# Audio tower: finish the expert gating, result and store one pipeline step earlier, with the loop unroll factor named as a constant

A Trainium2 kernel in raw Bass, reviewed for correctness before it was run.

## The reference

~~~python
import numpy as np
import jax
import jax.numpy as jnp
def _softmax(x, axis=-1):
    return jax.nn.softmax(x, axis=axis)
def _gelu(x):
    return jax.nn.gelu(x, approximate=True)
def _silu(x):
    return jax.nn.silu(x)
def _sigmoid(x):
    return jax.nn.sigmoid(x)
def _layernorm(x, axis=-1, eps=1e-05):
    m = jnp.mean(x, axis=axis, keepdims=True)
    v = jnp.var(x, axis=axis, keepdims=True)
    return (x - m) / jnp.sqrt(v + eps)
def _scatter_add(tgt, idx, src, axis=0):
    return tgt.at[idx].add(src)
def _segment_sum(src, seg, n):
    return jax.ops.segment_sum(src, seg, n)
kernel_name = 'mk_audio_tower_d1_tok_aud1d1024_r4_9935ac'
def setup_inputs(seed: int=0):
    np.random.seed(seed)
    _w = jnp.asarray
    def _rec_inputs():
        import jax
        import jax.numpy as jnp
        _rk = jax.random.key(seed)
        x = -0.000392918 + 0.999932 * jax.random.normal(jax.random.fold_in(_rk, 1), (64, 4000), jnp.float32)
        return x
    x = _rec_inputs()
    def _L0_tok_setup():
        import jax, jax.numpy as jnp
        import numpy as np
        FRAME_SIZE = 256
        HOP_LENGTH = 64
        HIDDEN_DIM = 256
        BATCH = 32
        SIGNAL_LEN = 131072
        key = jax.random.key(seed)
        k1, k2 = jax.random.split(key)
        audio = jax.random.normal(k1, (BATCH, SIGNAL_LEN), dtype=jnp.float32)
        W = jax.random.normal(k2, (FRAME_SIZE, HIDDEN_DIM), dtype=jnp.float32) * 0.02
        b = jnp.zeros((HIDDEN_DIM,), dtype=jnp.float32)
        return {'audio': audio, 'W': W, 'b': b}
    _L0_tok_all = _L0_tok_setup()
    _L0_tok_in = {k: v for k, v in _L0_tok_all.items() if k in ('W', 'b')}
    del _L0_tok_all
    def _L0_attn_setup():
        import jax, jax.numpy as jnp
        import numpy as np
        from math import sqrt
        EMBED = 256
        HEADS = 16
        key = jax.random.key(seed)
        k1, k2, k3, k4, k5 = jax.random.split(key, 5)
        x = jax.random.normal(k1, (2, 512, EMBED), dtype=jnp.float32)
        s = 1.0 / sqrt(EMBED)
        W_qkv = jax.random.normal(k2, (EMBED, 3 * EMBED), dtype=jnp.float32) * s
        b_qkv = jax.random.normal(k3, (3 * EMBED,), dtype=jnp.float32) * 0.01
        W_out = jax.random.normal(k4, (EMBED, EMBED), dtype=jnp.float32) * s
        b_out = jax.random.normal(k5, (EMBED,), dtype=jnp.float32) * 0.01
        return {'x': x, 'W_qkv': W_qkv, 'b_qkv': b_qkv, 'W_out': W_out, 'b_out': b_out}
    _L0_attn_all = _L0_attn_setup()
    _L0_attn_in = {k: v for k, v in _L0_attn_all.items() if k in ('W_qkv', 'b_qkv', 'W_out', 'b_out')}
    del _L0_attn_all
    def _L0_ffn_setup():
        import jax, jax.numpy as jnp
        import numpy as np
        EXPERT_NUM = 8
        CAPACITY = 100
        key = jax.random.key(seed)
        k1, k2, k3 = jax.random.split(key, 3)
        B, S, H, E = (8, 512, 256, EXPERT_NUM)
        x = jax.random.normal(k1, (B, S, H), dtype=jnp.float32)
        w_gate = jax.random.normal(k2, (H, E), dtype=jnp.float32) * 0.02
        w_expert = jax.random.normal(k3, (H, H), dtype=jnp.float32) * 0.02
        b_expert = jnp.zeros((H,), dtype=jnp.float32)
        return {'x': x, 'w_gate': w_gate, 'w_expert': w_expert, 'b_expert': b_expert}
    _L0_ffn_all = _L0_ffn_setup()
    _L0_ffn_in = {k: v for k, v in _L0_ffn_all.items() if k in ('w_gate', 'w_expert', 'b_expert')}
    del _L0_ffn_all
    return {'x': x, 'L0_tok_W': _L0_tok_in['W'], 'L0_tok_b': _L0_tok_in['b'], 'L0_attn_W_qkv': _L0_attn_in['W_qkv'], 'L0_attn_b_qkv': _L0_attn_in['b_qkv'], 'L0_attn_W_out': _L0_attn_in['W_out'], 'L0_attn_b_out': _L0_attn_in['b_out'], 'L0_ffn_w_gate': _L0_ffn_in['w_gate'], 'L0_ffn_w_expert': _L0_ffn_in['w_expert'], 'L0_ffn_b_expert': _L0_ffn_in['b_expert']}
def reference(x, L0_tok_W, L0_tok_b, L0_attn_W_qkv, L0_attn_b_qkv, L0_attn_W_out, L0_attn_b_out, L0_ffn_w_gate, L0_ffn_w_expert, L0_ffn_b_expert):
    import jax
    import jax.numpy as jnp
    def _L0_tok_ref(audio, W, b):
        import jax, jax.numpy as jnp
        import numpy as np
        FRAME_SIZE = 256
        HOP_LENGTH = 64
        HIDDEN_DIM = 256
        BATCH = 32
        SIGNAL_LEN = 131072
        signal_length = audio.shape[1]
        num_frames = (signal_length - FRAME_SIZE) // HOP_LENGTH + 1
        indices = jnp.arange(FRAME_SIZE)[None, :] + jnp.arange(num_frames)[:, None] * HOP_LENGTH
        frames = audio[:, indices]
        window = jnp.hanning(FRAME_SIZE).astype(audio.dtype)
        frames = frames * window[None, None, :]
        out = jnp.einsum('bnf,fh->bnh', frames, W) + b
        return out
    def _L0_attn_ref(x, W_qkv, b_qkv, W_out, b_out):
        import jax, jax.numpy as jnp
        import numpy as np
        from math import sqrt
        EMBED = 256
        HEADS = 16
        B, N, E = x.shape
        H = HEADS
        d = E // H
        qkv = x @ W_qkv + b_qkv
        q, k, v = jnp.split(qkv, 3, axis=2)
        q = q.reshape(B, N, H, d)
        k = k.reshape(B, N, H, d)
        v = v.reshape(B, N, H, d)
        energy = jnp.einsum('bqhe,bkhe->bqhk', q, k)
        attn = jax.nn.softmax(energy, axis=-1) / sqrt(E)
        out = jnp.einsum('bihv,bvhd->bihd', attn, v)
        out = out.reshape(B, N, E)
        return out @ W_out + b_out
    def _L0_ffn_ref(x, w_gate, w_expert, b_expert):
        import jax, jax.numpy as jnp
        import numpy as np
        EXPERT_NUM = 8
        CAPACITY = 100
        B, S, H = x.shape
        E, C = (EXPERT_NUM, CAPACITY)
        hs = x.reshape(-1, H)
        logits = hs @ w_gate
        probs = jax.nn.softmax(logits, axis=1)
        best = jnp.argmax(probs, axis=1)
        mask = jax.nn.one_hot(best, E, dtype=jnp.int32)
        gate = jnp.sum(probs * mask.astype(probs.dtype), axis=1)
        locations = jnp.cumsum(mask, axis=0) - 1
        mask = mask * (locations < C).astype(jnp.int32)
        loc_sum = jnp.sum(locations * mask, axis=1)
        new_gates = gate[:, None] * mask.astype(probs.dtype)
        loc_oh = jax.nn.one_hot(loc_sum, C, dtype=probs.dtype)
        combine = new_gates[:, :, None] * loc_oh[:, None, :]
        dispatch = (combine != 0).astype(hs.dtype)
        dispatched = jnp.einsum('tec,th->ech', dispatch, hs).reshape(E * C, H)
        expert_out = dispatched @ w_expert + b_expert
        combined = combine.reshape(-1, E * C) @ expert_out
        return combined.reshape(B, S, H)
    h = _L0_tok_ref(x, L0_tok_W, L0_tok_b)
    h = h + _L0_attn_ref(_layernorm(h, axis=-1), L0_attn_W_qkv, L0_attn_b_qkv, L0_attn_W_out, L0_attn_b_out)
    h = h + _L0_ffn_ref(_layernorm(h, axis=-1), L0_ffn_w_gate, L0_ffn_w_expert, L0_ffn_b_expert)
    return h
_drawn_inputs = setup_inputs
def setup_inputs(seed=0):
    import zlib
    import numpy as np
    out = dict(_drawn_inputs(seed))
    spreads = {'L0_tok_b': (0.0, 0.1), 'L0_ffn_b_expert': (0.0, 0.1)}
    factors = {'L0_attn_b_qkv': 7.913}
    for name, (base, spread) in spreads.items():
        noise = np.random.default_rng([zlib.crc32(name.encode()), seed]).standard_normal(out[name].shape)
        drawn = base * np.exp(spread * noise) if base else spread * noise
        out[name] = jnp.asarray(drawn.astype(out[name].dtype))
    for name, factor in factors.items():
        out[name] = (out[name] * factor).astype(out[name].dtype)
    return out
~~~

## The kernel before

This version passed the check below.

~~~python
from contextlib import ExitStack
import concourse.bass as bass
from concourse import mybir
F32 = mybir.dt.float32
BF16 = mybir.dt.bfloat16
ALU = mybir.AluOpType
ACT = mybir.ActivationFunctionType
AX = mybir.AxisListType
BATCH, SAMPLES = 64, 4000
FRAME, HOP, HID = 256, 64, 256
HEADS, HD = 16, 16
EXPERTS, CAPACITY = 8, 100
TOK = (SAMPLES - FRAME) // HOP + 1
BLOCKS = TOK + 2
PAIRS = BATCH // 2
HALF = 64
P = 128
KC = HID // P
HG = HEADS // KC
HP = HEADS // 2
EPS = 1e-5
class Pair:
    def __init__(self, i, c):
        self.static = isinstance(i, int)
        self.i, self.c = i, c
        self.n = 2 * i + c
        self.par = c % 2
        self.half = i + c // 2
    def exists(self):
        return not self.static or 0 <= self.n < PAIRS
    def __add__(self, k):
        return Pair(self.i, self.c + k)
    def __sub__(self, k):
        return Pair(self.i, self.c - k)
LOOP_FROM, LOOP_TO = 6, PAIRS - 6
FIRST_STEP, LAST_STEP = -6, PAIRS + 2
def steps(eng, step):
    for t in range(FIRST_STEP, LOOP_FROM):
        step(Pair(0, t))
    with eng.Fori(0, (LOOP_TO - LOOP_FROM) // 2) as i:
        step(Pair(i, LOOP_FROM))
        step(Pair(i, LOOP_FROM + 1))
    for t in range(LOOP_TO, LAST_STEP + 1):
        step(Pair(0, t))
def after(eng, sem, pair, each=1):
    if pair.exists():
        eng.wait_ge(sem, (pair.n + 1) * each)
def after_latest(eng, *events):
    for sem, pair, each in events:
        if pair.exists():
            after(eng, sem, pair, each)
            return
def after_dma(eng, sems, pair, count):
    if pair.exists():
        eng.wait_ge(sems[pair.par], (pair.half + 1) * 16 * count)
def audio_tower(nc, x, tok_w, tok_b, w_qkv, b_qkv, w_out, b_out, w_gate, w_expert, b_expert,
                window, ident_in, order_in, out):
    with ExitStack() as ctx:
        def sb(name, shape, dt=F32):
            return ctx.enter_context(nc.sbuf_tensor(name, shape, dt))
        def ps(name, shape, dt=F32):
            return ctx.enter_context(nc.psum_tensor(name, shape, dt))
        def sem(name):
            return ctx.enter_context(nc.semaphore(name))
        ident = sb("ident", [P, P])
        order_f = sb("order_f", [P, 2 * P + EXPERTS])
        order = sb("order", [P, 2 * P], BF16)
        rank = order_f[:, 2 * P:2 * P + EXPERTS]
        win = sb("win", [P, KC])
        wtok = sb("wtok", [P, KC, HID])
        wqkv = sb("wqkv", [P, KC, 3 * HID])
        wout = sb("wout", [P, KC, HID])
        wffn = sb("wffn", [P, KC, HID + EXPERTS])
        tokb = sb("tokb", [P, HID])
        expb = sb("expb", [P, HID])
        outb = sb("outb", [P, HID])
        qkvb = sb("qkvb", [P, 3 * KC])
        qkb, vb = qkvb[:, 0:2 * KC], qkvb[:, 2 * KC:3 * KC]
        vb_wide = sb("vb_wide", [P, KC, P])
        sums_of = sb("sums_of", [P, 2 * HD])
        eps = sb("eps", [P, 1])
        half_exp = sb("half_exp", [P, 1])
        blk = [sb(f"blk{j}", [P, P]) for j in range(2)]
        blkT = [sb(f"blkT{j}", [P, P + 4]) for j in range(2)]
        h = [sb(f"h{j}", [P, HID]) for j in range(2)]
        xn = [sb(f"xn{j}", [P, HID]) for j in range(2)]
        xnT = [sb(f"xnT{j}", [P, KC, P]) for j in range(2)]
        qk = [sb(f"qk{j}", [P, 2 * KC, P]) for j in range(2)]
        kdiag = [sb(f"kdiag{j}", [P, KC * 2, HG, TOK]) for j in range(2)]
        vdiag = [sb(f"vdiag{j}", [P, 2, HP, 2 * HD]) for j in range(2)]
        top = [sb(f"top{j}", [P, HEADS]) for j in range(2)]
        shifted = [sb(f"shifted{j}", [P, HEADS, TOK]) for j in range(2)]
        prob = [sb(f"prob{j}", [P, HEADS, HALF]) for j in range(2)]
        probT = [sb(f"probT{j}", [P, HP, P]) for j in range(2)]
        rsum = [sb(f"rsum{j}", [P, KC, P]) for j in range(2)]
        attT = [sb(f"attT{j}", [P, KC, P]) for j in range(2)]
        h2 = [sb(f"h2_{j}", [P, HID]) for j in range(2)]
        xn2 = [sb(f"xn2_{j}", [P, HID]) for j in range(2)]
        xn2T = [sb(f"xn2T{j}", [P, KC, P]) for j in range(2)]
        y_raw = [sb(f"y_raw{j}", [P, HID + EXPERTS]) for j in range(2)]
        y = [sb(f"y{j}", [P, HID]) for j in range(2)]
        res = [sb(f"res{j}", [P, HID]) for j in range(2)]
        stat = [[sb(f"stat{l}_{j}", [P, 6]) for j in range(2)] for l in range(2)]
        mv = [[sb(f"mv{l}_{j}", [P, 2]) for j in range(2)] for l in range(2)]
        veps = [[sb(f"veps{l}_{j}", [P, 1]) for j in range(2)] for l in range(2)]
        rstd = [[sb(f"rstd{l}_{j}", [P, 1]) for j in range(2)] for l in range(2)]
        resid = sb("resid", [P, PAIRS * HID])
        gtop = [sb(f"gtop{j}", [P, 1]) for j in range(2)]
        glog = [sb(f"glog{j}", [P, EXPERTS]) for j in range(2)]
        gexp = [sb(f"gexp{j}", [P, EXPERTS]) for j in range(2)]
        gsum = [sb(f"gsum{j}", [P, 1]) for j in range(2)]
        gate = [sb(f"gate{j}", [P, 1]) for j in range(2)]
        ghit = [sb(f"ghit{j}", [P, EXPERTS]) for j in range(2)]
        gbest = [sb(f"gbest{j}", [P, 1]) for j in range(2)]
        mask = [sb(f"mask{j}", [P, EXPERTS], BF16) for j in range(2)]
        place = [sb(f"place{j}", [P, EXPERTS]) for j in range(2)]
        keep8 = [sb(f"keep8_{j}", [P, EXPERTS]) for j in range(2)]
        kept = [sb(f"kept{j}", [P, 1]) for j in range(2)]
        weight = [sb(f"weight{j}", [P, 1]) for j in range(2)]
        carry = sb("carry", [P, EXPERTS])
        ps_s = ps("ps_s", [P, KC, 512])
        ps_pT = ps("ps_pT", [P, HP, P])
        ps_qk = ps("ps_qk", [P, 2 * KC, P])
        ps_t = ps("ps_t", [P, 512])
        ps_p = ps("ps_p", [P, 512])
        ps_o = ps("ps_o", [P, 2, KC, P])
        s_w_tok = sem("s_w_tok")
        s_w_qkv = sem("s_w_qkv")
        s_w_out = sem("s_w_out")
        s_w_ffn = sem("s_w_ffn")
        s_blocks = [sem(f"s_blocks{j}") for j in range(2)]
        s_kdiag = [sem(f"s_kdiag{j}") for j in range(2)]
        s_stored = [sem(f"s_stored{j}") for j in range(2)]
        s_zeroed = sem("s_zeroed")
        s_wtok = sem("s_wtok")
        s_order = sem("s_order")
        s_vb_wide = sem("s_vb_wide")
        s_vb_mm = sem("s_vb_mm")
        s_outb = sem("s_outb")
        blkT_done = sem("blkT_done")
        tok_done = sem("tok_done")
        xnT_done = sem("xnT_done")
        qk_done = sem("qk_done")
        v_done = sem("v_done")
        score_done = sem("score_done")
        pT_done = sem("pT_done")
        pv_done = sem("pv_done")
        out_done = sem("out_done")
        xn2T_done = sem("xn2T_done")
        ffn_done = sem("ffn_done")
        count_done = sem("count_done")
        blkT_ready = sem("blkT_ready")
        xnT_ready = sem("xnT_ready")
        v_ready = sem("v_ready")
        prob_ready = sem("prob_ready")
        pT_ready = sem("pT_ready")
        xn2T_ready = sem("xn2T_ready")
        gsum_ready = sem("gsum_ready")
        qk_ready = sem("qk_ready")
        y_raw_ready = sem("y_raw_ready")
        h_ready = sem("h_ready")
        stat_ready = [sem(f"stat_ready{l}") for l in range(2)]
        mv_ready = [sem(f"mv_ready{l}") for l in range(2)]
        xn_ready = sem("xn_ready")
        top_ready = sem("top_ready")
        shifted_ready = sem("shifted_ready")
        rsum_ready = sem("rsum_ready")
        att_ready = sem("att_ready")
        h2_ready = sem("h2_ready")
        xn2_ready = sem("xn2_ready")
        gtop_ready = sem("gtop_ready")
        glog_ready = sem("glog_ready")
        ghit_ready = sem("ghit_ready")
        gbest_ready = sem("gbest_ready")
        mask_ready = sem("mask_ready")
        gate_ready = sem("gate_ready")
        place_ready = sem("place_ready")
        kept_ready = sem("kept_ready")
        weight_ready = sem("weight_ready")
        carry_ready = sem("carry_ready")
        res_ready = sem("res_ready")
        veps_ready = [sem(f"veps_ready{l}") for l in range(2)]
        rstd_ready = [sem(f"rstd_ready{l}") for l in range(2)]
        resid_ready = sem("resid_ready")
        y_ready = sem("y_ready")
        block = ctx.enter_context(nc.Block())
        def row(v):
            return bass.AP(tensor=v.tensor, offset=v.offset, ap=[[0, P], [1, v.shape[0]]])
        @block.sync
        def _(sp):
            loads = [
                (s_w_tok, wtok[:], tok_w.rearrange("(c p) n -> p c n", p=P)),
                (s_w_tok, ident[:], ident_in),
                (s_w_tok, win[:], window),
                (s_w_tok, tokb[:], row(tok_b)),
                (s_w_qkv, wqkv[:], w_qkv.rearrange("(c p) n -> p c n", p=P)),
                (s_w_qkv, qkvb[:], b_qkv),
                (s_w_out, wout[:], w_out.rearrange("(c p) n -> p c n", p=P)),
                (s_w_out, outb[:], row(b_out)),
                (s_w_ffn, wffn[:, :, 0:HID], w_expert.rearrange("(c p) n -> p c n", p=P)),
                (s_w_ffn, wffn[:, :, HID:], w_gate.rearrange("(c p) n -> p c n", p=P)),
                (s_w_ffn, expb[:], row(b_expert)),
                (s_w_ffn, order_f[:], order_in),
            ]
            def load_blocks(u):
                after(sp, blkT_done, u - 2)
                for b in range(2):
                    src = x[0:1, 0:P]
                    src = bass.AP(tensor=src.tensor, offset=(2 * u.n + b) * SAMPLES, ap=[[HOP, BLOCKS], [1, P]])
                    sp.dma_start(blk[u.par][HALF * b:HALF * b + BLOCKS, :], src).then_inc(s_blocks[u.par], 16)
            def spread_k(u):
                after(sp, qk_ready, u, 2 * KC)
                after(sp, score_done, u - 2, KC)
                for hh in range(HG):
                    rows = slice(HD * hh, HD * hh + HD)
                    src = qk[u.par][rows, KC:2 * KC, :].rearrange("p c (b n) -> p (c b) n", b=2)[:, :, 0:TOK]
                    sp.dma_start(kdiag[u.par][rows, :, hh, :], src).then_inc(s_kdiag[u.par], 16)
            def store(u):
                after(sp, res_ready, u)
                for b in range(2):
                    dst = bass.AP(tensor=out.tensor, offset=(2 * u.n + b) * TOK * HID, ap=[[HID, TOK], [1, HID]])
                    sp.dma_start(dst, res[u.par][HALF * b:HALF * b + TOK, :]).then_inc(s_stored[u.par], 16)
            sp.wait_ge(s_zeroed, 1)
            first = True
            def step(t):
                nonlocal first
                if (t - 3).exists():
                    store(t - 3)
                if (t + 2).exists():
                    if t.static and t.n == -2:
                        sp.wait_ge(s_zeroed, 2)
                    spread_k(t + 2)
                if (t + 6).exists():
                    load_blocks(t + 6)
                if first:
                    for landed, dst, src in loads:
                        sp.dma_start(dst, src).then_inc(landed, 16)
                    first = False
            steps(sp, step)
            for j in range(2):
                sp.wait_ge(s_stored[j], PAIRS // 2 * 2 * 16)
        @block.gpsimd
        def _(pool):
            for t_ in blk:
                last = nc.gpsimd.memset(t_[:], 0.0)
            last.then_inc(s_zeroed, 1)
            for t_ in kdiag:
                last = nc.gpsimd.memset(t_[:], 0.0)
            last.then_inc(s_zeroed, 1)
            nc.gpsimd.memset(eps[:], EPS)
            nc.gpsimd.memset(half_exp[:], -0.5)
            for t_ in blkT + vdiag + prob + [carry, sums_of]:
                last = nc.gpsimd.memset(t_[:], 0.0)
            last.then_inc(s_zeroed, 1)
            pool.wait_ge(s_zeroed, 3)
            def inverse_deviation(l, u):
                after(pool, mv_ready[l], u)
                nc.gpsimd.tensor_tensor(veps[l][u.par][:], mv[l][u.par][:, 1:2], eps[:], ALU.add).then_inc(veps_ready[l], 1)
                after(pool, veps_ready[l], u)
                nc.gpsimd.tensor_tensor(rstd[l][u.par][:], veps[l][u.par][:], half_exp[:], ALU.pow).then_inc(rstd_ready[l], 1)
            def attention_residual(u):
                if u.static and u.n == 0:
                    pool.wait_ge(s_outb, 1)
                after(pool, h_ready, u)
                nc.gpsimd.tensor_tensor(resid[:, bass.ds(u.n * HID, HID)], h[u.par][:], outb[:], ALU.add).then_inc(resid_ready, 1)
            def expert_bias(u):
                after(pool, y_raw_ready, u)
                after(pool, res_ready, u - 2)
                nc.gpsimd.tensor_tensor(y[u.par][:], y_raw[u.par][:, 0:HID], expb[:], ALU.add).then_inc(y_ready, 1)
            def step(t):
                if (t - 2).exists():
                    expert_bias(t - 2)
                if (t - 1).exists():
                    inverse_deviation(1, t - 1)
                if (t + 3).exists():
                    inverse_deviation(0, t + 3)
                    attention_residual(t + 3)
            steps(pool, step)
        @block.scalar
        def _(act):
            act.wait_ge(s_zeroed, 3)
            def transposed_xn2(u):
                after(act, xn2T_done, u)
                after(act, ffn_done, u - 2)
                nc.scalar.copy(xn2T[u.par][:], ps_t[:, 0:HID]).then_inc(xn2T_ready, 1)
            def exponentials(u):
                after(act, shifted_ready, u, KC)
                after(act, pT_done, u - 2, KC)
                nc.scalar.activation(prob[u.par][:, :, 0:TOK], shifted[u.par][:], ACT.Exp).then_inc(prob_ready, 1)
            def values(u):
                after(act, v_done, u)
                after(act, pv_done, u - 2)
                for r in range(2):
                    rows = slice(HALF * r, HALF * r + HALF)
                    nc.scalar.copy(vdiag[u.par][rows, :, :, HD * r:HD * r + HD],
                                   ps_t[rows, 0:HID].rearrange("k (b p d) -> k b p d", b=2, d=HD)).then_inc(v_ready, 1)
            def queries_keys(u):
                after(act, qk_done, u)
                after(act, score_done, u - 2, KC)
                after_dma(act, s_kdiag, u - 2, HG)
                for m in range(2 * KC):
                    nc.scalar.activation(qk[u.par][:, m, :], ps_qk[:, m, :], ACT.Identity, bias=qkb[:, m:m + 1]).then_inc(qk_ready, 1)
            def expert(u):
                after(act, ffn_done, u)
                after(act, y_ready, u - 2)
                after(act, glog_ready, u - 2)
                nc.scalar.copy(y_raw[u.par][:], ps_p[:, 0:HID + EXPERTS]).then_inc(y_raw_ready, 1)
            def gate_sum(u):
                after(act, glog_ready, u)
                nc.scalar.activation(gexp[u.par][:], glog[u.par][:], ACT.Exp, accum_out=gsum[u.par][:]).then_inc(gsum_ready, 1)
            def transposed_blocks(u):
                after(act, blkT_done, u)
                after(act, tok_done, u - 2)
                nc.scalar.copy(blkT[u.par][:, 0:P], ps_t[:, 0:P]).then_inc(blkT_ready, 1)
            def transposed_probs(u):
                after(act, pv_done, u - 2)
                for g in range(KC):
                    if u.exists():
                        act.wait_ge(pT_done, u.n * KC + g + 1)
                    part = slice(g * HP // KC, (g + 1) * HP // KC)
                    nc.scalar.copy(probT[u.par][:, part, :], ps_pT[:, part, :]).then_inc(pT_ready, 1)
            def transposed_xn(u):
                after(act, xnT_done, u)
                after(act, v_done, u - 2)
                nc.scalar.copy(xnT[u.par][:], ps_t[:, 0:HID]).then_inc(xnT_ready, 1)
            def step(t):
                if (t + 2).exists():
                    transposed_xn(t + 2)
                if (t - 2).exists():
                    expert(t - 2)
                if t.exists():
                    exponentials(t)
                if (t + 2).exists():
                    queries_keys(t + 2)
                if (t + 1).exists():
                    values(t + 1)
                if (t - 2).exists():
                    gate_sum(t - 2)
                if t.exists():
                    transposed_probs(t)
                if (t + 4).exists():
                    transposed_blocks(t + 4)
                if (t - 1).exists():
                    transposed_xn2(t - 1)
            steps(act, step)
        @block.vector
        def _(dve):
            def window_weights():
                dve.wait_ge(s_w_tok, 4 * 16)
                for c in range(KC):
                    nc.vector.tensor_scalar(wtok[:, c, :], wtok[:, c, :], win[:, c:c + 1], None, ALU.mult).then_inc(s_wtok, 1)
            def value_bias():
                dve.wait_ge(s_w_qkv, 2 * 16)
                dve.wait_ge(s_zeroed, 3)
                for c in range(KC):
                    nc.vector.tensor_scalar(vb_wide[:, c, :], vb[:, c:c + 1].to_broadcast([P, P]), 1.0 / HID ** 0.5, None, ALU.mult).then_inc(s_vb_wide, 1)
                for r in range(2):
                    last = nc.vector.memset(sums_of[HALF * r:HALF * r + TOK, HD * r:HD * r + HD], HID ** 0.5)
                last.then_inc(s_vb_wide, 1)
            def output_bias():
                dve.wait_ge(s_w_out, 2 * 16)
                dve.wait_ge(s_vb_mm, 1)
                nc.vector.tensor_tensor(outb[:], ps_p[:, 0:HID], outb[:], ALU.add).then_inc(s_outb, 1)
            def token_order():
                dve.wait_ge(s_w_ffn, 4 * 16)
                nc.vector.tensor_copy(order[:], order_f[:, 0:2 * P]).then_inc(s_order, 1)
            def aggregate(l, u):
                nc.vector.bn_aggr(mv[l][u.par][:], stat[l][u.par][:]).then_inc(mv_ready[l], 1)
            def residual(u):
                after(dve, res_ready, u - 2)
                after(dve, out_done, u)
                after(dve, resid_ready, u)
                nc.vector.tensor_tensor(h2[u.par][:], ps_p[:, 0:HID], resid[:, bass.ds(u.n * HID, HID)], ALU.add).then_inc(h2_ready, 1)
                after(dve, h2_ready, u)
                nc.vector.bn_stats(stat[1][u.par][:], h2[u.par][:]).then_inc(stat_ready[1], 1)
            def normalize2(u):
                after(dve, rstd_ready[1], u)
                after(dve, xn2T_done, u - 2)
                nc.vector.tensor_scalar(xn2[u.par][:], h2[u.par][:], mv[1][u.par][:, 0:1], rstd[1][u.par][:], ALU.subtract, ALU.mult).then_inc(xn2_ready, 1)
            def gate_value(u):
                after(dve, gsum_ready, u)
                nc.vector.reciprocal(gate[u.par][:], gsum[u.par][:]).then_inc(gate_ready, 1)
            def queue_places(u):
                j = u.par
                after(dve, count_done, u)
                after(dve, carry_ready, u - 1)
                nc.vector.tensor_tensor(place[j][:], ps_qk[:, 0, 0:EXPERTS], carry[:], ALU.add).then_inc(place_ready, 1)
                nc.vector.tensor_tensor(carry[:], ps_qk[:, 0, EXPERTS:2 * EXPERTS], carry[:], ALU.add).then_inc(carry_ready, 1)
            def gate_weight(u):
                j = u.par
                after(dve, place_ready, u)
                nc.vector.scalar_tensor_tensor(keep8[j][:], place[j][:], float(CAPACITY), mask[j][:], ALU.is_le, ALU.mult,
                                               accum_out=kept[j][:]).then_inc(kept_ready, 1)
                after(dve, kept_ready, u)
                after(dve, gate_ready, u)
                nc.vector.tensor_tensor(weight[j][:], kept[j][:], gate[j][:], ALU.mult).then_inc(weight_ready, 1)
            def result(u):
                after(dve, weight_ready, u)
                after(dve, y_ready, u)
                after_dma(dve, s_stored, u - 2, 2)
                nc.vector.scalar_tensor_tensor(res[u.par][:], y[u.par][:], weight[u.par][:], h2[u.par][:], ALU.mult, ALU.add).then_inc(res_ready, 1)
            def maximum(u, g):
                dve.wait_ge(score_done, u.n * KC + g + 1)
                nc.vector.tensor_reduce(top[u.par][:, g * HG:(g + 1) * HG],
                                        ps_s[:, g, 0:HG * TOK].rearrange("q (h k) -> q h k", h=HG), AX.X, ALU.max).then_inc(top_ready, 1)
            def shift(u, g):
                dve.wait_ge(top_ready, u.n * KC + g + 1)
                part = slice(g * HG, (g + 1) * HG)
                nc.vector.tensor_tensor(shifted[u.par][:, part, :], ps_s[:, g, 0:HG * TOK].rearrange("q (h k) -> q h k", h=HG),
                                        top[u.par][:, part].unsqueeze(2).to_broadcast([P, HG, TOK]), ALU.subtract).then_inc(shifted_ready, 1)
            def logits(u):
                j = u.par
                after(dve, y_raw_ready, u)
                nc.vector.tensor_reduce(gtop[j][:], y_raw[j][:, HID:], AX.X, ALU.max).then_inc(gtop_ready, 1)
                after(dve, gtop_ready, u)
                nc.vector.tensor_scalar(glog[j][:], y_raw[j][:, HID:], gtop[j][:], None, ALU.subtract).then_inc(glog_ready, 1)
            def best_expert(u):
                j = u.par
                after(dve, glog_ready, u)
                nc.vector.scalar_tensor_tensor(ghit[j][:], glog[j][:], 0.0, rank, ALU.is_ge, ALU.mult).then_inc(ghit_ready, 1)
                after(dve, ghit_ready, u)
                nc.vector.tensor_reduce(gbest[j][:], ghit[j][:], AX.X, ALU.max).then_inc(gbest_ready, 1)
                after(dve, gbest_ready, u)
                nc.vector.tensor_scalar(mask[j][:], rank, gbest[j][:], None, ALU.is_equal).then_inc(mask_ready, 1)
            def tokens(u):
                after(dve, tok_done, u)
                after(dve, resid_ready, u - 2)
                nc.vector.tensor_tensor(h[u.par][:], ps_p[:, 0:HID], tokb[:], ALU.add).then_inc(h_ready, 1)
                after(dve, h_ready, u)
                nc.vector.bn_stats(stat[0][u.par][:], h[u.par][:]).then_inc(stat_ready[0], 1)
            def normalize(u):
                after(dve, rstd_ready[0], u)
                after(dve, xnT_done, u - 2)
                nc.vector.tensor_scalar(xn[u.par][:], h[u.par][:], mv[0][u.par][:, 0:1], rstd[0][u.par][:], ALU.subtract, ALU.mult).then_inc(xn_ready, 1)
            def inverse_sums(u):
                after(dve, pv_done, u)
                nc.vector.reciprocal(rsum[u.par][:], ps_o[:, 1, :, :]).then_inc(rsum_ready, 1)
            def attention_out(u):
                after(dve, rsum_ready, u)
                after(dve, out_done, u - 2)
                nc.vector.tensor_tensor(attT[u.par][:], ps_o[:, 0, :, :], rsum[u.par][:], ALU.mult).then_inc(att_ready, 1)
            def step(t):
                if t.static and t.n == -2:
                    value_bias()
                if t.static and t.n == -1:
                    output_bias()
                    token_order()
                if (t + 2).exists():
                    normalize(t + 2)
                if (t - 1).exists():
                    inverse_sums(t - 1)
                    attention_out(t - 1)
                if (t - 3).exists():
                    queue_places(t - 3)
                if t.exists():
                    maximum(t, 0)
                    after(dve, prob_ready, t - 2)
                    shift(t, 0)
                    maximum(t, 1)
                    shift(t, 1)
                if (t - 2).exists():
                    logits(t - 2)
                if (t - 3).exists():
                    gate_weight(t - 3)
                    result(t - 3)
                if (t - 1).exists():
                    residual(t - 1)
                    after(dve, stat_ready[1], t - 1)
                if (t - 2).exists():
                    best_expert(t - 2)
                if (t - 1).exists():
                    aggregate(1, t - 1)
                if (t + 3).exists():
                    tokens(t + 3)
                if (t - 1).exists():
                    normalize2(t - 1)
                if (t + 3).exists():
                    after(dve, stat_ready[0], t + 3)
                if (t - 2).exists():
                    gate_value(t - 2)
                if (t + 3).exists():
                    aggregate(0, t + 3)
            window_weights()
            steps(dve, step)
        @block.tensor
        def _(pe):
            pe.wait_ge(s_w_tok, 4 * 16)
            pe.wait_ge(s_wtok, KC)
            def output_bias():
                pe.wait_ge(s_w_out, 2 * 16)
                pe.wait_ge(s_vb_wide, KC + 1)
                pe.wait_ge(h_ready, 2)
                for c in range(KC):
                    last = nc.tensor.matmul(ps_p[:, 0:HID], vb_wide[:, c, :], wout[:, c, :], start=(c == 0), stop=(c == KC - 1))
                last.then_inc(s_vb_mm, 1)
                pe.wait_ge(s_outb, 1)
                pe.wait_ge(s_order, 1)
            def transpose_blocks(u):
                after_dma(pe, s_blocks, u, 2)
                after_latest(pe, (v_ready, u - 3, 2), (xnT_ready, u - 2, 1), (blkT_ready, u - 1, 1))
                nc.tensor.transpose(ps_t[:, 0:P], blk[u.par][:], ident[:]).then_inc(blkT_done, 1)
            def tokens(u):
                after(pe, blkT_ready, u)
                after_latest(pe, (h2_ready, u - 4, 1), (h_ready, u - 1, 1))
                for c in range(KC):
                    last = nc.tensor.matmul(ps_p[:, 0:HID], blkT[u.par][:, 2 * c:2 * c + P], wtok[:, c, :], start=(c == 0), stop=(c == KC - 1))
                last.then_inc(tok_done, 1)
            def transpose_xn(u):
                after(pe, xn_ready, u)
                after_latest(pe, (xn2T_ready, u - 4, 1), (blkT_ready, u + 1, 1))
                for c in range(KC):
                    last = nc.tensor.transpose(ps_t[:, P * c:P * c + P], xn[u.par][:, P * c:P * c + P], ident[:])
                last.then_inc(xnT_done, 1)
            def queries_keys(u):
                after(pe, xnT_ready, u)
                after_latest(pe, (carry_ready, u - 5, 1), (qk_ready, u - 1, 2 * KC))
                for m in range(2 * KC):
                    for c in range(KC):
                        last = nc.tensor.matmul(ps_qk[:, m, :], wqkv[:, c, P * m:P * m + P], xnT[u.par][:, c, :], start=(c == 0), stop=(c == KC - 1))
                last.then_inc(qk_done, 1)
            def values(u):
                after_latest(pe, (xnT_ready, u + 1, 1), (xn2T_ready, u - 3, 1))
                for b in range(2):
                    for c in range(KC):
                        for r in range(2):
                            w = wqkv[:, c, 2 * HID:3 * HID].rearrange("f (p r d) -> f r p d", r=2, d=HD)[:, r]
                            last = nc.tensor.matmul(ps_t[HALF * r:HALF * r + HALF, P * b:P * b + P],
                                                    xnT[u.par][:, c, HALF * b:HALF * b + HALF], w,
                                                    start=(c == 0), stop=(c == KC - 1))
                last.then_inc(v_done, 1)
            def scores(u):
                after_dma(pe, s_kdiag, u, HG)
                after(pe, qk_ready, u, 2 * KC)
                after(pe, shifted_ready, u - 1, KC)
                for g in range(KC):
                    for b in range(2):
                        last = nc.tensor.matmul(ps_s[HALF * b:HALF * b + HALF, g, 0:HG * TOK],
                                                qk[u.par][:, g, HALF * b:HALF * b + HALF],
                                                kdiag[u.par][:, 2 * g + b, :, :].rearrange("p h k -> p (h k)"), start=True, stop=True)
                    last.then_inc(score_done, 1)
            def transpose_probs(u):
                after(pe, prob_ready, u)
                after(pe, pT_ready, u - 1, KC)
                for p in range(HP):
                    last = nc.tensor.transpose(ps_pT[:, p, :], prob[u.par][:, 2 * p:2 * p + 2, :].rearrange("q h k -> q (h k)"), ident[:])
                    if p % (HP // KC) == HP // KC - 1:
                        last.then_inc(pT_done, 1)
            def weighted_values(u):
                after(pe, v_ready, u, 2)
                after(pe, att_ready, u - 1)
                quads = HP // KC
                for g in range(KC):
                    pe.wait_ge(pT_ready, u.n * KC + g + 1)
                    for b in range(2):
                        for c in range(quads):
                            p = g * quads + c
                            nc.tensor.matmul(ps_o[2 * HD * c:2 * HD * (c + 1), 0, g, HALF * b:HALF * b + HALF],
                                             vdiag[u.par][:, b, p, :], probT[u.par][:, p, HALF * b:HALF * b + HALF], start=True, stop=True)
                for c in range(quads):
                    last = nc.tensor.matmul(ps_o[2 * HD * c:2 * HD * (c + 1), 1, :, :], sums_of[:], probT[u.par][:, c::quads, :], start=True, stop=True)
                last.then_inc(pv_done, 1)
            def project(u):
                after(pe, att_ready, u)
                after_latest(pe, (y_raw_ready, u - 1, 1), (h_ready, u + 3, 1))
                for c in range(KC):
                    last = nc.tensor.matmul(ps_p[:, 0:HID], attT[u.par][:, c, :], wout[:, c, :], start=(c == 0), stop=(c == KC - 1))
                last.then_inc(out_done, 1)
            def transpose_xn2(u):
                after(pe, xn2_ready, u)
                after_latest(pe, (blkT_ready, u + 5, 1), (v_ready, u + 2, 2), (xn2T_ready, u - 1, 1))
                for c in range(KC):
                    last = nc.tensor.transpose(ps_t[:, P * c:P * c + P], xn2[u.par][:, P * c:P * c + P], ident[:])
                last.then_inc(xn2T_done, 1)
            def expert(u):
                after(pe, xn2T_ready, u)
                after_latest(pe, (h_ready, u + 4, 1), (h2_ready, u, 1))
                for c in range(KC):
                    last = nc.tensor.matmul(ps_p[:, 0:HID + EXPERTS], xn2T[u.par][:, c, :], wffn[:, c, :], start=(c == 0), stop=(c == KC - 1))
                last.then_inc(ffn_done, 1)
            def counts(u):
                after(pe, mask_ready, u)
                after_latest(pe, (qk_ready, u + 4, 2 * KC), (carry_ready, u - 1, 1))
                for c in range(2):
                    last = nc.tensor.matmul(ps_qk[:, 0, EXPERTS * c:EXPERTS * (c + 1)], order[:, P * c:P * c + P], mask[u.par][:], start=True, stop=True)
                last.then_inc(count_done, 1)
            def step(t):
                if t.static and t.n == -2:
                    pe.wait_ge(s_w_qkv, 2 * 16)
                if t.static and t.n == -1:
                    output_bias()
                if t.exists():
                    scores(t)
                if (t + 2).exists():
                    transpose_xn(t + 2)
                if (t - 2).exists():
                    expert(t - 2)
                if (t + 2).exists():
                    queries_keys(t + 2)
                if (t - 1).exists():
                    project(t - 1)
                if (t + 1).exists():
                    values(t + 1)
                if t.exists():
                    transpose_probs(t)
                if (t + 3).exists():
                    tokens(t + 3)
                if (t - 2).exists():
                    counts(t - 2)
                if (t + 4).exists():
                    transpose_blocks(t + 4)
                if t.exists():
                    weighted_values(t)
                if (t - 1).exists():
                    transpose_xn2(t - 1)
            steps(pe, step)
_INS = ["x", "L0_tok_W", "L0_tok_b", "L0_attn_W_qkv", "L0_attn_b_qkv", "L0_attn_W_out", "L0_attn_b_out",
        "L0_ffn_w_gate", "L0_ffn_w_expert", "L0_ffn_b_expert"]
def kernel(**inputs):
    import numpy as np
    import concourse.bacc as bacc
    from concourse.bass_utils import run_bass_kernel_spmd
    window = np.hanning(FRAME).astype(np.float32).reshape(KC, P).T
    ident = np.eye(P, dtype=np.float32)
    real = (np.arange(P) % HALF < TOK)[:, None]
    upto = np.arange(P)[:, None] <= np.arange(P)[None, :]
    rank = np.broadcast_to(EXPERTS - np.arange(EXPERTS), (P, EXPERTS))
    order = np.concatenate([upto & real, np.broadcast_to(real, (P, P)), rank], 1).astype(np.float32)
    inputs = dict(inputs, L0_attn_b_qkv=np.asarray(inputs["L0_attn_b_qkv"]).reshape(3 * KC, P).T)
    nc = bacc.Bacc("TRN2", target_bir_lowering=False, num_devices=1)
    arrays, args = {}, []
    consts = {"window": window, "ident": ident, "order": order}
    for name in _INS + list(consts):
        a = np.ascontiguousarray(consts[name] if name in consts else inputs[name])
        arrays[f"in_{name}"] = a
        args.append(nc.dram_tensor(f"in_{name}", a.shape, mybir.dt.from_np(a.dtype), kind="ExternalInput").ap())
    out = nc.dram_tensor("out", (BATCH, TOK, HID), F32, kind="ExternalOutput").ap()
    audio_tower(nc, *args, out)
    r = run_bass_kernel_spmd(nc, [arrays], core_ids=[0])
    return r.results[0]["out"]
~~~

## The change

The tail of each pair's work (queue positions, gate weight, final result) moves from the middle of the step three behind to the end of the step two behind, after the counts and gate sum it uses. The store follows one step earlier as well, so the pipeline needs one step fewer to empty and `LAST_STEP` becomes `PAIRS + 1`. The hardware loop's unroll factor becomes the constant `UNROLL`, still 2, from which the pair index and half index are computed.

~~~diff
--- before.py
+++ after.py
@@ -22,25 +22,26 @@
 class Pair:
     def __init__(self, i, c):
         self.static = isinstance(i, int)
         self.i, self.c = i, c
-        self.n = 2 * i + c
+        self.n = UNROLL * i + c
         self.par = c % 2
-        self.half = i + c // 2
+        self.half = UNROLL // 2 * i + c // 2
     def exists(self):
         return not self.static or 0 <= self.n < PAIRS
     def __add__(self, k):
         return Pair(self.i, self.c + k)
     def __sub__(self, k):
         return Pair(self.i, self.c - k)
+UNROLL = 2
 LOOP_FROM, LOOP_TO = 6, PAIRS - 6
-FIRST_STEP, LAST_STEP = -6, PAIRS + 2
+FIRST_STEP, LAST_STEP = -6, PAIRS + 1
 def steps(eng, step):
     for t in range(FIRST_STEP, LOOP_FROM):
         step(Pair(0, t))
-    with eng.Fori(0, (LOOP_TO - LOOP_FROM) // 2) as i:
-        step(Pair(i, LOOP_FROM))
-        step(Pair(i, LOOP_FROM + 1))
+    with eng.Fori(0, (LOOP_TO - LOOP_FROM) // UNROLL) as i:
+        for k in range(UNROLL):
+            step(Pair(i, LOOP_FROM + k))
     for t in range(LOOP_TO, LAST_STEP + 1):
         step(Pair(0, t))
 def after(eng, sem, pair, each=1):
     if pair.exists():
@@ -223,10 +224,10 @@
             sp.wait_ge(s_zeroed, 1)
             first = True
             def step(t):
                 nonlocal first
-                if (t - 3).exists():
-                    store(t - 3)
+                if (t - 2).exists():
+                    store(t - 2)
                 if (t + 2).exists():
                     if t.static and t.n == -2:
                         sp.wait_ge(s_zeroed, 2)
                     spread_k(t + 2)
@@ -449,21 +450,16 @@
                     normalize(t + 2)
                 if (t - 1).exists():
                     inverse_sums(t - 1)
                     attention_out(t - 1)
-                if (t - 3).exists():
-                    queue_places(t - 3)
                 if t.exists():
                     maximum(t, 0)
                     after(dve, prob_ready, t - 2)
                     shift(t, 0)
                     maximum(t, 1)
                     shift(t, 1)
                 if (t - 2).exists():
                     logits(t - 2)
-                if (t - 3).exists():
-                    gate_weight(t - 3)
-                    result(t - 3)
                 if (t - 1).exists():
                     residual(t - 1)
                     after(dve, stat_ready[1], t - 1)
                 if (t - 2).exists():
@@ -479,8 +475,12 @@
                 if (t - 2).exists():
                     gate_value(t - 2)
                 if (t + 3).exists():
                     aggregate(0, t + 3)
+                if (t - 2).exists():
+                    queue_places(t - 2)
+                    gate_weight(t - 2)
+                    result(t - 2)
             window_weights()
             steps(dve, step)
         @block.tensor
         def _(pe):
~~~

## The check

The check is the build for the chip, then a run in the instruction-level simulator with its race detector on. The run must end, and the outputs must be finite and agree with the reference within bounds. The ways it can end:

A. it passes
B. a data race: two accesses to the same memory (SBUF, PSUM or DRAM) that nothing orders, a PSUM bank conflict among them
C. a semaphore race: a wait that different increments can meet, or an increment or clear that is not ordered with a wait and can change what the wait sees
D. deadlock or hang: instructions wait on each other for ever, whether the build finds the cycle, the simulator stops, or the run times out
E. NaN or inf turns up in an output or on the way
F. wrong values: finite, but they differ from the reference by more than the check allows
G. a read of memory that was never written or still holds another tile's data, or an access out of bounds
H. the build refuses the kernel: no space, an operand or instruction that the hardware rules do not allow, or a check of the builder such as low-precision accumulation
I. the chip stops the program with an error

## The review, before the run

**Deadlock from the earlier waits.** This is the first risk, because DVE now ends step t by waiting on PE, Pool and ACT work of pair t-2 and on SP work of pair t-4.
- `count_done(t-2)` comes from PE step t. Ahead of `counts(t-2)` in that step, PE needs `xn_ready(t+2)`, `h_ready(t+2)`, `shifted_ready(t-1)`, `att_ready(t-1)`, `h2_ready(t-1)` and `mask_ready(t-2)` from DVE. DVE issues all of these before its new tail.
- `counts` also waits for `qk_ready(t+2)`. ACT supplies it in step t from `qk_done(t+2)`, which PE has already issued.
- `queries_keys(t+2)` waits for `carry_ready(u-5)`, which is pair t-3. That increment now comes at the end of DVE step t-1, earlier than before.
- `y_ready(t-2)` is Pool's first item of step t. It needs `y_raw_ready(t-2)` from ACT step t and `res_ready(t-4)` from DVE step t-2.
- `gate_sum(t-2)`, which raises `gsum_ready(t-2)`, itself waits only for `glog_ready(t-2)`, issued by `logits` earlier in the DVE step.
- `s_stored(t-4)` comes from SP step t-2.

**SP order.** `store(t-2)` now heads SP step t and holds `spread_k(t+2)` and `load_blocks(t+6)` until DVE step t ends. PE uses those first at step t+2, in `scores(t+2)` and `transpose_blocks(t+6)`. DVE steps t and t+1 need only SP steps t-2 and t-1. The graph has no cycle.

**ps_qk, one bank with three users.** PE writes counts(t-2) after `qk_ready(t+2)`, so ACT has finished reading. DVE reads in `queue_places(t-2)` after `count_done`. The next PE write is `queries_keys(t+3)` in step t+1, which waits for `carry_ready(t-2)`, incremented by the second DVE read. With no later query pair (t ≥ 30), `counts(t-2)` falls back to `carry_ready(t-3)`, set at the end of DVE step t-1. At the head, `queries_keys(5)` is the first to meet `carry_ready(0)`, and counts(0) precedes it. All closed.

**SBUF buffers of the moved code.**
- `mask`: `gate_weight` reads it after `count_done`, and PE had waited on `mask_ready` before counting. `best_expert(t)` rewrites the same parity two steps later.
- `gate`: `gate_value(t-2)` comes earlier in the step, and `after(dve, gate_ready, u)` orders the read.
- `place`, `kept`, `weight` and `carry` keep their own waits and are touched only by DVE after carry's initial zeroing, which is covered by `s_zeroed` 3.
- `y`: read after `y_ready(u)`; Pool rewrites it only after `res_ready(u-2)`.
- `h2`: `residual(t)` in step t+1 waits for `res_ready(t-2)`, already issued.
- `res`: `after_dma(dve, s_stored, u - 2, 2)` guards the rewrite, and the store waits for `res_ready(u)`.

Other DVE code that followed the old tail position now runs after the same pair's tail has ended in the previous step, so implied orderings only become stronger.

**Counts over the trips.** The steps are -6 to 5 static, ten loop trips of two covering 6 to 25, then 26 to 33. Pair 31 is t-2 at t=33, so DVE result, PE counts, ACT gate sum, Pool bias and SP store all reach it. Each parity stores 16 pairs × 2 DMAs × 16 = 512, equal to the final wait. In the loop every offset from t-5 to t+6 lies within 0 to 31 (1 at least, 31 at most), so treating loop pairs as existing is sound.

**Index arithmetic.** `UNROLL * i` is the old `2 * i`. `UNROLL // 2 * i` parses as `1 * i`, so `half` is unchanged. The store's pair t-2 has c=4 and 5 in the loop, giving parities 0 and 1 and half i+2, which is right. `UNROLL` is a module global defined before any Pair is made.

**Shared DMA semaphores.** `store(u)` waits on `res_ready(u)`, whose producer waited for `s_stored(u-2)` in full, so increments of two stores on one parity never mix.

**Numerics and shapes.** No instruction or operand changes, and `queue_places` still runs in pair order, so carry accumulates identically.

**Least trust.** The end-of-step wait on `count_done(t-2)` deserves the least trust, because it adds same-step PE-to-DVE coupling. Every PE wait before `counts` was traced to DVE work earlier in the step. A smaller doubt is building `1 * i` from a loop register; `2 * i` already used the same operation.

A 0.93, B 0.02, C 0.01, D 0.02, E 0.003, F 0.007, G 0.003, H 0.005, I 0.002

Forecast: A

## The result

The version passed the check.

## An earlier try

An earlier version of this change deadlocked:

~~~text
DeadlockException: Deadlock detected!
simulate(): machine quiescent with 17 timeline(s) still parked — deadlock:
  core 0 I-1129: parked on SemWait { wait: SyncWait { sync_type: semaphore, id: 117, ant_name: Some("tok_done"), wait_mode: sem_ge_imm, wait_value: Some(1), wait_reg: None }, receive_overhead_ns: 7 }
  core 0 I-1131: parked on DeviceAcquire { device: Engine { engine: DVE, component: WAIT_STAGE }, role: OTHER, parts: DeviceParts { mask: 65535, mode: 0 } }
  core 0 I-1133: parked on DeviceAcquire { device: Engine { engine: DVE, component: WAIT_STAGE }, role: OTHER, parts: DeviceParts { mask: 65535, mode: 0 } }
  core 0 I-1135: parked on DeviceAcquire { device: Engine { engine: DVE, component: WAIT_STAGE }, role: OTHER, parts: DeviceParts { mask: 65535, mode: 0 } }
  core 0 I-2023: parked on SemWait { wait: SyncWait { sync_type: semaphore, id: 111, ant_name: Some("s_wtok"), wait_mode: sem_ge_imm, wait_value: Some(2), wait_reg: None }, receive_overhead_ns: 12 }
  core 0 I-399: parked on SemWait { wait: SyncWait { sync_type: semaphore, id: 140, ant_name: Some("mv_ready0"), wait_mode: sem_ge_imm, wait_value: Some(1), wait_reg: None }, receive_overhead_ns: 35 }
[cut]
~~~

From that version to this one:

~~~diff
--- before.py
+++ after.py
@@ -480,6 +480,7 @@
                     queue_places(t - 2)
                     gate_weight(t - 2)
                     result(t - 2)
+            window_weights()
             steps(dve, step)
         @block.tensor
         def _(pe):
~~~

## Which parts matter

Each of these was run through the same check:

- the change without its part at lines 26 to 28 (from `self.n = 2 * i + c`) of the kernel before: passed the check
- the change without its part at lines 40 to 42 (from `with eng.Fori(0, (LOOP_TO - LOOP_FROM) // 2) as i:`) of the kernel before: passed the check

## Why

**Where the tail stands.** `queue_places(t - 2)` begins with `after(dve, count_done, u)`. PE raises that semaphore in `counts(t - 2)`, which waits with `after(pe, mask_ready, u)`. DVE raises `mask_ready` in `best_expert(t - 2)`, which stands earlier in the same DVE step than the moved tail. The holder comes before the waiter in DVE's order, so this chain makes no cycle.

The small slip would be to change t-3 to t-2 at the old positions. `queue_places(t - 2)` would then stand ahead of `best_expert(t - 2)`. DVE would wait for counts that need a mask it had yet to write, first at t = 2 with pair 0. That variant was not run.

`gate_value(t - 2)` also precedes `gate_weight(t - 2)`, so `after(dve, gate_ready, u)` can be met.

**Other waits of PE before `counts`.** In step t they also reach ACT. `prob_ready(t)` needs `shifted_ready(t)`, which DVE issues well before the tail. `xnT_ready(t+2)` needs PE's own earlier transpose. `xn2T_ready(t-2)`, `pT_ready(t-1)` and `blkT_ready(t+3)` belong to ACT step t-1. `y_raw_ready(t-2)` needs `ffn_done(t-2)`, which PE has already issued. None needs DVE's new tail of step t.

**The bank of `ps_qk`.** It holds 4 × 128 fp32 values per partition, one 2 KiB bank, shared by PE, ACT and DVE. Up to t = 29 PE writes counts(t-2) only after `(qk_ready, u + 4, 2 * KC)`, so ACT has read queries and keys of pair t+2. `queries_keys(t+3)` overwrites the bank in step t+1 after `(carry_ready, u - 5, 1)`, which is carry of pair t-2. That increment sits on the later of the two DVE reads. From t = 30 the fallback `(carry_ready, u - 1, 1)` orders successive counts.

**Store and final step.** The shorter range needs both the tail and the store one step earlier. At t = 33, `LAST_STEP`, pair t-2 is 31, so `result(31)` and `store(31)` are emitted. Each parity then collects 16 × 2 × 16 = 512, the value the final SP wait asks for. Had the store stayed at t-3 with the shorter range, pair 31 would never be stored and SP would wait for ever. That was not run either.

**Buffers.** `res` is rewritten only after `after_dma(dve, s_stored, u - 2, 2)`. That store is in SP step t-2 and itself waits only for `res_ready(t-4)`, raised at the end of DVE step t-2. `residual` still waits for `after(dve, res_ready, u - 2)` before it overwrites `h2`; that result now finishes one step earlier.

**The earlier try.** It differs from this version by one line, the call `window_weights()` before `steps(dve, step)`. Only that function increments `s_wtok`. PE waits with `pe.wait_ge(s_wtok, KC)` before any of its steps, and the trace shows an instruction parked on `s_wtok` with wait value 2, which is `KC`. DVE's first blocking wait is in `tokens(0)` at t = -3, matching `tok_done` at 1. Pool is parked on `mv_ready0`, which DVE would raise later. PE waits for DVE's missing increments, and DVE and Pool wait behind PE. Restoring the call was enough to pass, so the moved tail was not the cause of that deadlock.

**Parts left out.** Returning the pair index arithmetic, or the loop header, to its old form also passes. With `UNROLL` at 2 both forms give the same numbers, so those parts are inert.

**Not settled.** No run moves the tail without the store or without `LAST_STEP`. No run uses another `UNROLL`, and no timing is shown.

## On a chip

The pass says nothing about speed: whether the shorter drain outweighs DVE's new wait at the end of each step for PE's counts is not shown. On a chip the single bank of `ps_qk` stays a sensitive place, since the Trainium skill's page "PSUM — Partial Sum Buffer" says that two engines in one bank and quadrant at once raise an error and are not stalled. The code orders these accesses by semaphores, but no chip run is shown.

## The review in hindsight

The forecast was right. The deciding step was to find that DVE issues every increment of its own that `counts(t-2)` needs before its new tail, and then to count `LAST_STEP` against the final store wait of 512.

Two gaps remain. Near its close the review says "Every PE wait before `counts` was traced to DVE work earlier in the step", but among PE's waits it named DVE's semaphores and, of ACT's, only `qk_ready(t+2)`. It passed over PE's waits on `prob_ready(t)`, `xnT_ready(t+2)`, `xn2T_ready(t-2)` and `y_raw_ready(t-2)`, and on `pT_ready(t-1)` and `blkT_ready(t+3)`. All of them hold, but each needed its own line.

It also never checked the setup calls next to the moved block. `window_weights()` stands directly after the new tail, and PE's `pe.wait_ge(s_wtok, KC)` depends on it. The earlier try lost exactly that call and deadlocked, while this version keeps it.

## What to carry to other kernels

When work moves to an earlier pipeline step, place each new wait and its holder in the code order of both engines, and follow the chain through every engine in between. Recount the last step against every final wait, because a shortened range drops the last pair of any producer or store that is left behind. Check too that the one-time calls beside an edited block are still there: in the earlier try one lost setup call on DVE left a semaphore at zero and stopped PE and Pool, whose own code was sound.
